# A change to a kernel

A Trainium2 kernel in Tile for eight cores. Each change is traced through the code before it is run; then its result is given, and at the end why.

## The inputs

From the reference program:

~~~python
kernel_name = 'mk_seq_preln_d1_jaxref_r4_85541d'
_drawn_inputs = setup_float32
def setup_float32(seed: int=0):
    np.random.seed(seed)
    _w = jnp.asarray
    def _L0_attn_setup():
        import jax, jax.numpy as jnp
        import numpy as np
        B, T, D, H = (64, 128, 256, 256)
        key = jax.random.key(0)
        k1, k2, k3 = jax.random.split(key, 3)
        scale = 0.02
        return {'x': jax.random.normal(k1, (B, T, D), dtype=jnp.float32), 'Wi': jax.random.normal(k2, (H, D), dtype=jnp.float32) * scale, 'bi': jnp.zeros((H,), dtype=jnp.float32), 'Wh': jax.random.normal(k3, (H, H), dtype=jnp.float32) * scale, 'bh': jnp.zeros((H,), dtype=jnp.float32)}
    _L0_attn_in = _L0_attn_setup()
    def _L0_ffn_setup():
        import jax, jax.numpy as jnp
        import numpy as np
        B, T, D = (4, 512, 256)
        H, DH, E, SEL = (8, 64, 5, 2)
        def _topk_mask(logits, k):
            _, idx = jax.lax.top_k(logits, k)
            return jnp.sum(jax.nn.one_hot(idx, logits.shape[-1], dtype=logits.dtype), axis=-2)
        key = jax.random.key(0)
        ks = jax.random.split(key, 7)
        s = 0.02
        x = jax.random.normal(ks[0], (B, T, D), dtype=jnp.float32)
        Wq = jax.random.normal(ks[1], (D, H * DH), dtype=jnp.float32) * s
        Wk = jax.random.normal(ks[2], (D, H * DH), dtype=jnp.float32) * s
        Ws = jax.random.normal(ks[3], (D, H * E), dtype=jnp.float32) * s
        Wd = jax.random.normal(ks[4], (D, H * E), dtype=jnp.float32) * s
        Wv = jax.random.normal(ks[5], (E, D, DH), dtype=jnp.float32) * s
        Wo = jax.random.normal(ks[6], (E, DH, D), dtype=jnp.float32) * s
        return {'x': x, 'Wq': Wq, 'Wk': Wk, 'Ws': Ws, 'Wd': Wd, 'Wv': Wv, 'Wo': Wo}
    _L0_ffn_in = _L0_ffn_setup()
    _d = {'L0_attn_x': _L0_attn_in['x'], 'L0_attn_Wi': _L0_attn_in['Wi'], 'L0_attn_bi': _L0_attn_in['bi'], 'L0_attn_Wh': _L0_attn_in['Wh'], 'L0_attn_bh': _L0_attn_in['bh'], 'L0_ffn_Wq': _L0_ffn_in['Wq'], 'L0_ffn_Wk': _L0_ffn_in['Wk'], 'L0_ffn_Ws': _L0_ffn_in['Ws'], 'L0_ffn_Wd': _L0_ffn_in['Wd'], 'L0_ffn_Wv': _L0_ffn_in['Wv'], 'L0_ffn_Wo': _L0_ffn_in['Wo']}
    _x0 = _d['L0_attn_x']
    _d['L0_attn_x'] = jax.random.normal(jax.random.fold_in(jax.random.key(0), 1), (2, 2048, 256), dtype=_x0.dtype)
    del _x0
    return _d
def setup_float32(seed=0):
    import zlib
    import numpy as np
    out = dict(_drawn_inputs(seed))
    spreads = {'L0_attn_bi': (0.0, 0.1), 'L0_attn_bh': (0.0, 0.1)}
    factors = {'L0_ffn_Wq': 8.0,
     'L0_ffn_Wk': 8.0,
     'L0_ffn_Ws': 7.448,
     'L0_ffn_Wd': 5.795,
     'L0_ffn_Wv': 2.752,
     'L0_ffn_Wo': 2.773}
    for name, (base, spread) in spreads.items():
        noise = np.random.default_rng([zlib.crc32(name.encode()), seed]).standard_normal(out[name].shape)
        drawn = base * np.exp(spread * noise) if base else spread * noise
        out[name] = jnp.asarray(drawn.astype(out[name].dtype))
    for name, factor in factors.items():
        out[name] = (out[name] * factor).astype(out[name].dtype)
    return out
def setup_inputs():
    return {k: jnp.asarray(v).astype(jnp.bfloat16) for k, v in setup_float32(0).items()}
~~~

## The kernel

This version passes the check below. Parts that the changes do not touch are left out, as marked.

~~~python
import ml_dtypes
import numpy as np
import concourse.bass as bass
from concourse import mybir
ACT = mybir.ActivationFunctionType
OP = mybir.AluOpType
AX = mybir.AxisListType
ET = mybir.EngineType
F32 = mybir.dt.float32
I32 = mybir.dt.int32
BF = mybir.dt.bfloat16
NH = 8
ROUNDS = 8
# ... lines 14 to 21 stand in the diff
RING = 14
def input_shard_spec():
    return {}
def exact_path(tc, ins, out):
    nc = tc.nc
    V, S, G, P = nc.vector, nc.scalar, nc.gpsimd, nc.tensor
    bf = ml_dtypes.bfloat16
    identf_d = nc.inline_tensor(np.eye(128, dtype=np.float32), name="fb_ident_f")
    identb_d = nc.inline_tensor(np.eye(128).astype(bf), name="fb_ident_b")
    xf = ins["L0_attn_x"][:, :, :].rearrange("b t d -> (b t) d")
    of = out[:, :, :].rearrange("b t d -> (b t) d")
# ... lines 33 to 36 left out
    ):
        identf = k.tile([128, 128], F32, name="f_identf")
        identb = k.tile([128, 128], BF, name="f_identb")
        nc.sync.dma_start(out=identf[:], in_=identf_d[:, :])
# ... lines 41 to 60 left out
        wo = k.tile([128, 3, 256], BF, name="f_wo")
        wof = ins["L0_ffn_Wo"][:, :, :].rearrange("e k d -> (e k) d")
        nc.sync.dma_start(out=wo[:, 0:2, :], in_=wof[0:256, :].rearrange("(a p) d -> p a d", p=128))
        nc.sync.dma_start(out=wo[0:64, 2, :], in_=wof[256:320, :])
# ... lines 65 to 67 left out
        with nc.allow_non_contiguous_dma("bias vectors"):
            for i, n in enumerate(("L0_attn_bi", "L0_attn_bh")):
                nc.sync.dma_start(out=bb[:, i, :], in_=ins[n][:].rearrange("(a p) -> p a", p=128))
        V.tensor_tensor(bias[:], bb[:, 0, :], bb[:, 1, :], OP.add)
        def layer_norm(dst, src):
# ... lines 73 to 77 left out
            S.activation(rs[:], mv[:, 1:2], ACT.Sqrt, bias=eps[:, 0:1])
            V.reciprocal(rs[:], rs[:])
            V.tensor_scalar(dst, src, mv[:, 0:1], rs[:, 0:1], OP.subtract, OP.mult)
        with tc.psum_pool(name="fp", bufs=1) as ps:
            for i, n in enumerate(("L0_attn_Wi", "L0_attn_Wh")):
# ... lines 83 to 85 left out
                for a in range(2):
                    for b in range(2):
                        P.transpose(m[:, b, a * 128:(a + 1) * 128], wb[:, a, b * 128:(b + 1) * 128], identb[:])
                V.tensor_copy(wT[:, i], m[:])
            with tc.For_i(0, 16, 1) as n:
                for b in range(2):
                    xt = t.tile([128, 256], BF, name="f_xt")
                    xv = ins["L0_attn_x"][b, :, :].rearrange("(n p) d -> n p d", p=128)
                    nc.sync.dma_start(out=xt[:], in_=xv[bass.ds(n, 1), :, :].squeeze(0))
# ... lines 95 to 97 left out
                    for a in range(2):
                        P.transpose(tr[:, a, :], xn[:, a * 128:(a + 1) * 128], identf[:])
# ... lines 100 to 102 left out
                    for mm in range(2):
                        for a in range(2):
                            P.matmul(xi[:, mm, :], wT[:, 0, a, mm * 128:(mm + 1) * 128], xT[:, a, :],
                                     start=a == 0, stop=a == 1)
                    for mm in range(2):
                        V.tensor_scalar(H[:, mm, b, bass.ds(n * 128, 128)], xi[:, mm, :], bias[:, mm:mm + 1], None,
                                        OP.add)
# ... lines 110 to 112 left out
            with tc.For_i(0, 256, 1) as i:
                xin = t.tile([128, 2, 2, 8], F32, name="f_xin")
                V.tensor_copy(xin[:], H[:, :, :, bass.ds(i * 8, 8)])
                for u in range(8):
                    r = ps.tile([128, 2, 2], F32, name="f_r")
                    for mm in range(2):
                        for j in range(2):
                            P.matmul(r[:, mm, :], wT[:, 1, j, mm * 128:(mm + 1) * 128], hc[:, j, :],
                                     start=j == 0, stop=j == 1)
                    V.tensor_tensor(hz[:], r[:], xin[:, :, :, u], OP.add)
                    S.activation(hc[:], hz[:], ACT.Tanh)
                    V.tensor_copy(xin[:, :, :, u], hc[:])
                V.tensor_copy(H[:, :, :, bass.ds(i * 8, 8)], xin[:])
            with tc.For_i(0, 16, 1) as n:
                for b in range(2):
                    xt = t.tile([128, 256], BF, name="f_xt")
                    xv = ins["L0_attn_x"][b, :, :].rearrange("(n p) d -> n p d", p=128)
                    nc.sync.dma_start(out=xt[:], in_=xv[bass.ds(n, 1), :, :].squeeze(0))
# ... lines 131 to 133 left out
                    for a in range(2):
                        P.transpose(tr[:, a, :], hs[:, a, :], identf[:])
                    x2 = t.tile([128, 256], F32, name="f_x2")
                    V.tensor_tensor(x2[:], tr[:].rearrange("p a b -> p (a b)"), xt[:], OP.add)
# ... lines 138 to 142 left out
                    for a in range(2):
                        P.transpose(tr2[:, a, :], xn[:, a * 128:(a + 1) * 128], identf[:])
# ... lines 145 to 148 left out
                    for p in range(4):
                        for which, dst in ((0, QT), (1, KT)):
                            m = ps.tile([128, 128], F32, name="f_xi")
                            c0 = which * 512 + p * 128
                            for a in range(2):
                                P.matmul(m[:], wq[:, a, c0:c0 + 128], xTb[:, a, :], start=a == 0, stop=a == 1)
                            V.tensor_copy(dst[:, p, bass.ds(n * 128 + b * 2048, 128)], m[:])
                    lg = ps.tile([128, 80], F32, name="f_m")
                    for a in range(2):
                        P.matmul(lg[:], xT[:, a, :], wg[:, a, :], start=a == 0, stop=a == 1)
                    gl = t.tile([128, 16, 5], F32, name="f_gl")
                    V.tensor_copy(gl[:].rearrange("p g e -> p (g e)"), lg[:])
                    cmp = t.tile([128, 16, 5, 5], F32, name="f_cmp")
                    V.memset(cmp[:], 0.0)
                    for e in range(5):
                        ge = gl[:, :, e:e + 1]
                        if e > 0:
                            V.tensor_tensor(cmp[:, :, e, 0:e], gl[:, :, 0:e], ge.to_broadcast([128, 16, e]), OP.is_ge)
                        if e < 4:
                            V.tensor_tensor(cmp[:, :, e, e + 1:5], gl[:, :, e + 1:5],
                                            ge.to_broadcast([128, 16, 4 - e]), OP.is_gt)
                    mk = t.tile([128, 16, 5], F32, name="f_mk")
                    V.tensor_reduce(mk[:], cmp[:], AX.X, OP.add)
# ... lines 172 to 175 left out
                    S.activation(sg[:], gl[:, 0:8, :], ACT.Tanh, scale=0.5)
                    V.tensor_scalar(sg[:], sg[:], 1.0, 0.5, OP.add, OP.mult)
# ... lines 178 to 181 left out
                    xvs = t.tile([128, 5, 64], F32, name="f_xvs")
# ... lines 183 to 193 left out
        ):
            with tc.For_i(0, 16, 1) as n:
                for b in range(2):
# ... lines 197 to 204 left out
                    for h in range(8):
# ... lines 206 to 226 left out
                        at = t.tile([128, 64], F32, name="f_at")
# ... lines 228 to 236 left out
                    gT = t.tile([128, 3, 128], BF, name="f_gT")
# ... lines 238 to 249 left out
def kernel(tc, ins, outs):
    nc = tc.nc
    x, out = ins["L0_attn_x"], outs[0]
    V, S, G, P = nc.vector, nc.scalar, nc.gpsimd, nc.tensor
# ... lines 254 to 261 left out
    ):
# ... lines 263 to 270 left out
        def misctile(shape, dt=F32):
            return miscp.tile(shape, dt, name="misc", tag="misc")
        def acctile(shape):
            return accp.tile(shape, F32, name="acc", tag="acc")
# ... lines 275 to 301 left out
        S.dma_start(out=identb[:], in_=identb_d[:, :])
        S.dma_start(out=wi[:], in_=ins["L0_attn_Wi"][:, :].rearrange("(a p) d -> p a d", p=128))
        S.dma_start(out=wh[:], in_=ins["L0_attn_Wh"][:, :].rearrange("(a p) d -> p a d", p=128))
        G.dma_start(out=b2[0:1, :], in_=ins["L0_attn_bi"][:].unsqueeze(0))
        G.dma_start(out=b2[1:2, :], in_=ins["L0_attn_bh"][:].unsqueeze(0))
        S.dma_start(out=wqk[:, :, 0:512], in_=ins["L0_ffn_Wq"][:, :].rearrange("(a p) d -> p a d", p=128))
        S.dma_start(out=wqk[:, :, 512:1024], in_=ins["L0_ffn_Wk"][:, :].rearrange("(a p) d -> p a d", p=128))
# ... lines 309 to 313 left out
        G.dma_start(out=wvg[:, :, 320:360], in_=ins["L0_ffn_Ws"][:, :].rearrange("(a p) d -> p a d", p=128))
        G.dma_start(out=wvg[:, :, 360:400], in_=ins["L0_ffn_Wd"][:, :].rearrange("(a p) d -> p a d", p=128))
        wo = w.tile([128, 3, 256], BF, name="wo")
        wof = ins["L0_ffn_Wo"][:, :, :].rearrange("e k d -> (e k) d")
        G.dma_start(out=wo[:, 0:2, :], in_=wof[0:256, :].rearrange("(a p) d -> p a d", p=128))
        G.dma_start(out=wo[0:64, 2, :], in_=wof[256:320, :])
# ... lines 320 to 337 left out
        identf = w.tile([128, 128], F32, name="identf")
# ... lines 339 to 352 left out
        wvc = w.tile([128, 2, 320], BF, name="wvc")
# ... lines 354 to 384 left out
        S.activation(rs1[:], mv[:, :, 1], ACT.Sqrt, bias=epsc[:, 0:1])
        S.activation(xf8[:], epsc[:], ACT.Tanh)
# ... lines 387 to 389 left out
        V.tensor_tensor(rs1[0:NH, 4:5], rs1[0:NH, 4:5], hf[:], OP.mult)
# ... lines 391 to 394 left out
        trs = [etile(b, [128, 2, 136]) for b in (4, 5, "M", "X")]
        V.tensor_scalar(xnh[:], xhalo[:], mv[0:NH, 4, 0:1], rs1[0:NH, 4:5], OP.subtract, OP.mult)
        def xhat_a(g):
            c0, c1 = COLS[g]
            V.tensor_scalar(xn[:, g, :], xo[:, g, :], mv[:, g, 0:1], rs1[:, g:g + 1], OP.subtract, OP.mult)
            tr = trs[g]
            for dk in range(2):
                o = 0
                if g == 0:
                    o = NH
                    P.transpose(tr[:, dk, 0:NH], xnh[:, dk * 128:(dk + 1) * 128], identf[0:NH, 0:NH])
                P.transpose(tr[:, dk, o:o + 128], xn[:, g, dk * 128:(dk + 1) * 128], identf[:])
            S.copy(xhi[:, :, c0:c1], tr[:, :, 0:c1 - c0])
# ... lines 408 to 412 left out
        def fill(g):
# ... lines 414 to 416 left out
            R.append(r)
            for i, xx in enumerate((xhi, xlo)):
                for mm in range(2):
                    ms = slice(mm * 128, (mm + 1) * 128)
                    if i == 0:
                        P.matmul(r[:, mm, 0:n], b2[:, ms], fl2[:, c0:c1], start=mm == 0, stop=False,
                                 skip_group_check=True)
                    for dk in range(2):
                        P.matmul(r[:, mm, 0:n], wiT[:, dk, ms], xx[:, dk, c0:c1], start=False,
                                 stop=i == 1 and dk == 1, skip_group_check=True)
# ... lines 427 to 430 left out
        def tanh_step(k, g):
# ... lines 432 to 435 left out
            if k == 1:
                S.activation(d[:, :, 1 + c0:1 + c1], r[:, :, 0:n], ACT.Tanh)
                return
            cur = hof(k)
            S.activation(cur[:, :, c0:c1], r[:, :, 0:n], ACT.Tanh)
# ... lines 441 to 443 left out
        def mm_step(k, g):
# ... lines 445 to 447 left out
            for mm in range(2):
                for j in range(2):
                    P.matmul(R[g][:, mm, 0:n], whT[:, j, mm * 128:(mm + 1) * 128], d[:, j, c0:c1],
                             start=False, stop=j == 1, skip_group_check=True)
# ... lines 452 to 474 left out
        for i in range(2):
            G.tensor_tensor(wsq[:], wqk[:, :, i * 512:(i + 1) * 512], wqk[:, :, i * 512:(i + 1) * 512], OP.mult)
            f = 256
            while f >= 1:
                dst = wsq[:, :, 0:f] if f > 1 else nsq[:, i, :].unsqueeze(2)
                G.tensor_tensor(dst, wsq[:, :, 0:f], wsq[:, :, f:2 * f], OP.add)
                f //= 2
        x2b = w.tile([128, 2, 512], BF, name="x2b")
# ... lines 483 to 487 left out
        xvb = w.tile([128, 4, 320], BF, name="xvb")
# ... lines 489 to 495 left out
        okw = w.tile([128, 1], F32, name="okw")
        nrm = [None]
        def norm0():
            nrm[0] = etile(5, [128, 4])
            P.matmul(nrm[0][:], onesf[:], nsq[:].rearrange("p a b -> p (a b)"), start=True, stop=True)
        norm_ops = [
            norm0,
            lambda: V.tensor_copy(nr[:], nrm[0][:]),
            lambda: V.tensor_tensor(nr[:, 0:2], nr[:, 0:4:2], nr[:, 1:4:2], OP.add),
            lambda: V.tensor_tensor(nr[:, 0:1], nr[:, 0:1], nr[:, 1:2], OP.mult),
            lambda: V.tensor_scalar(okw[:], nr[:, 0:1], QK_MAX * QK_MAX, None, OP.is_le),
            lambda: V.tensor_scalar(onesf[:], onesf[:], okw[:, 0:1], None, OP.mult),
        ]
        for k in range(2, ROUNDS):
            for g in range(4):
                tanh_step(k, g)
                if norm_ops and k >= 6 and g > 0:
                    norm_ops.pop(0)()
                if evq and g == 2:
                    center_ev(*evq.pop(0))
                mm_step(k, g)
                if pieces and g in (0, 2):
                    bank, a, part, lo, hi_, fin = pieces.pop(0)
# ... lines 519 to 521 left out
                    if fin:
                        evq.append((cm[0], a, part))
        q0, k0, stt = etile(4, [128, 512]), etile(5, [128, 512]), etile("M", [128, 4, 2])
        xvs = []
        lg = acctile([128, 4, 80])
        def logits(q):
            for dk in range(2):
                P.matmul(lg[:, q, :], x2f[:, dk, q * 128:(q + 1) * 128], wgc[:, dk, :],
                         start=dk == 0, stop=dk == 1)
        for g in range(4):
            c = slice(g * 128, g * 128 + 128)
            tanh_step(ROUNDS, g)
            hs = hof(ROUNDS)[:, :, NH + g * 128:NH + g * 128 + 128]
            V.tensor_tensor(x2b[:, :, c], xT[:, :, c], hs, OP.add)
            G.tensor_tensor(x2f[:, :, c], xT[:, :, c], hs, OP.add)
            for which, dst in ((0, q0), (1, k0)):
                for dk in range(2):
                    P.matmul(dst[:, c], wqkc[:, dk, which * 512:which * 512 + 128], x2b[:, dk, c],
                             start=dk == 0, stop=dk == 1)
# ... lines 541 to 552 stand in the diff
        for g in range(4):
            for dk in range(2):
                P.matmul(stt[:, g, 1:2], sq[:, dk, g * 128:g * 128 + 128], mean1[:], start=False,
                         stop=dk == 1, skip_group_check=True)
# ... lines 557 to 574 stand in the diff
            V.tensor_tensor(diag[:, h2 * 2:h2 * 2 + 2, :], identf[:].unsqueeze(1).to_broadcast([128, 2, 128]),
                            rst[:, h2 * 2:h2 * 2 + 2].unsqueeze(2).to_broadcast([128, 2, 128]), OP.mult)
        gl = [w.tile([128, 32, 5], F32, name=f"gl{i}") for i in range(2)]
        gls = w.tile([128, 4, 40], F32, name="gls")
        cmp = w.tile([128, 4, 32, 5], BF, name="cmp")
        c2 = w.tile([128, 2, 32, 5], BF, name="c2")
        rank = [w.tile([128, 32, 5], BF, name=f"rank{i}") for i in range(2)]
        rsth = w.tile([128, 4], F32, name="rsth")
        th = w.tile([128, 4, 40], F32, name="th")
        wv = w.tile([128, 4, 8, 5], BF, name="wv")
        mo_mask = w.tile([128, 4, 40], BF, name="mo_mask")
        def rank_ops(i):
            g_ = gl[i]
            def op(e, lo, hi_, cop):
                n = hi_ - lo
                dst = cmp[:, lo:hi_, :, e].rearrange("p a g -> p g a")
                src = g_[:, :, lo:hi_] if cop == OP.is_ge else g_[:, :, lo + 1:hi_ + 1]
                return lambda: V.tensor_tensor(dst, src, g_[:, :, e:e + 1].to_broadcast([128, 32, n]), cop)
            ops = [op(e, 0, e, OP.is_ge) for e in range(1, 5)] + [op(e, e, 4, OP.is_gt) for e in range(4)]
            ops.append(lambda: V.tensor_tensor(c2[:], cmp[:, 0:2], cmp[:, 2:4], OP.add))
            ops.append(lambda: V.tensor_tensor(rank[i][:], c2[:, 0], c2[:, 1], OP.add))
# ... lines 596 to 610 stand in the diff
                                   rank[0][:].rearrange("p (q g) e -> p q (g e)", q=4), 2.0, th[:],
                                   OP.is_lt, OP.mult)
        def gates_o():
            for f in rank_ops(1):
                f()
            V.tensor_scalar(mo_mask[:], rank[1][:].rearrange("p (q g) e -> p q (g e)", q=4), 2.0, None, OP.is_lt)
        def qk_mm(dst, which, p):
            for dk in range(2):
                P.matmul(dst, wqkc[:, dk, which * 512 + p * 128:which * 512 + p * 128 + 128], x2b[:, dk, :],
                         start=dk == 0, stop=dk == 1)
        for h2 in range(2):
            c = slice(h2 * 256, h2 * 256 + 256)
            bc = etile(h2, [128, 256])
# ... lines 624 to 635 stand in the diff
            c.__exit__(None, None, None)
        ew_cm.__exit__(None, None, None)
        sc_cms = [tc.psum_pool(name=f"sc{i}", bufs=1) for i in range(3)]
        scps = [c.__enter__() for c in sc_cms]
        nsc = [0]
        def sctile(i=None):
            if i is None:
                i = (0, 2)[nsc[0] % 2]
                nsc[0] += 1
            return scps[i].tile([128, 2, 512], F32, name=f"sc{i}", tag="sc")
# ... lines 646 to 649 left out
        t2_cm = tc.sbuf_pool(name="t2", bufs=2, reuse_waits="tile")
        t2 = t2_cm.__enter__()
# ... lines 652 to 655 left out
        oall = [w.tile([128, 8, n], BF, name=f"oall{i}") for i, n in enumerate((512, 256, 258))]
        krem = [[w.tile([128, 2, 512], BF, name=f"krem{i}_{j}") for j in range(3)] for i in range(2)]
        vrem = [[w.tile([128, 4, 4, 65], BF, name=f"vrem{i}_{j}") for j in range(3)] for i in range(2)]
        ofin = [w.tile([128, 2, 256], BF, name=f"ofin{i}") for i in range(2)]
        olast = w.tile([128, 258], BF, name="olast")
        G.memset(olast[:, 256:258], 1.0)
        with tc.collective(replica_groups=ALL8, sems=7,
                           shared_outs=[t[:] for t in kall + vall + oall]) as cc:
            def gather(i, dst, src):
                inc = cc.remote_dma_broadcast_einops(
                    dst[:], src, remote_sem=cc.sems[i], repeat="R p f -> S R p f" if i < 4 else "R p f -> S p R f")
# ... lines 667 to 672 left out
            tiles = [(p, ps, 0, half) for p in range(4) for ps in range(2) for half in range(2)]
            tiles += [(p, ps, j, half) for (p, ps) in chunks[:-1] for j in range(1, 4) for half in range(2)]
            tiles += [(3, 1, j, qt) for qt in ("a", "b") for j in range(1, 4)]
            prob = {}
            def qk(p, ps, j, half):
                kt_ = kown[:, p, :] if j == 0 else krem[p // 2][j - 1][:, p % 2, :]
                t = sctile()
                if half in ("a", "b"):
                    q0_ = ps * 256 + (128 if half == "b" else 0)
                    for kt in range(4):
                        for hh in range(2):
                            b = hh * 64
                            P.matmul(t[:, hh, kt * 128:(kt + 1) * 128], kt_[b:b + 64, kt * 128:(kt + 1) * 128],
                                     qT[b:b + 64, p, q0_:q0_ + 128], start=True, stop=True)
                for k2 in range(2 if half in (0, 1) else 0):
                    kt = half * 2 + k2
                    for hh in range(2):
                        b = hh * 64
                        P.matmul(t[:, hh, k2 * 256:(k2 + 1) * 256], kt_[b:b + 64, kt * 128:(kt + 1) * 128],
                                 qT[b:b + 64, p, ps * 256:(ps + 1) * 256], start=True, stop=True)
                pt = (opool if j == 0 else ppool).tile([128, 2, 512], BF, name="po" if j == 0 else "pt")
                S.activation(pt[:], t[:], ACT.Exp, scale=0.125)
                prob[(p, ps, j, half)] = pt
            wvx = {}
            def gv_expand(hh, q):
                t = t2.tile([128, 4, 5, 64], BF, name="wvx", bufs=6)
                G.tensor_copy(t[:], wv[:, q, hh * 4:hh * 4 + 4, :].unsqueeze(3).to_broadcast([128, 4, 5, 64]))
                wvx[(hh, q)] = t
            def gv_mul(hh, q, direct=False):
                pr = t2.tile([128, 4, 5, 64], BF, name="pr", bufs=4)
                xb = xvb[:, q, :].rearrange("p (e k) -> p e k", e=5).unsqueeze(1).to_broadcast([128, 4, 5, 64])
                wb = wv[:, q, hh * 4:hh * 4 + 4, :].unsqueeze(3).to_broadcast([128, 4, 5, 64])
                V.tensor_tensor(pr[:], xb, wb if direct else wvx[(hh, q)][:], OP.mult)
                wvx[(hh, q, "p")] = pr
            vps = {}
            def gv_sum(hh, q):
                if hh not in vps:
                    vps[hh] = sctile(1)
                pr = wvx[(hh, q, "p")]
                o = vps[hh][:, q // 2, (q % 2) * 256:(q % 2) * 256 + 256]
                first = (q // 2, hh) not in vps
                vps[(q // 2, hh)] = True
                for e in range(5):
                    P.matmul(o.rearrange("p (h k) -> p h k", h=4), identb[:], pr[:, :, e, :],
                             start=first and e == 0, stop=e == 4, skip_group_check=True)
            def gv_ev(hh, u, eng):
                dst = vown[hh][:, u * 2:u * 2 + 2, :, 0:64]
                src = vps[hh][:, u, :].rearrange("p (q h k) -> p q h k", q=2, h=4)
                (S.copy if eng is S else V.tensor_copy)(dst, src)
            Gs = [w.tile([128, 2, 320], F32, name=f"G{i}") for i in range(2)]
            oacc = {}
            npair = [0]
            accs = {}
            def pair(n):
                k = npair[0]
                npair[0] += 1
                if k < 3 or k % 2 == 0:
# ... lines 730 to 744 stand in the diff
                    parts = [(hh, pt[:, hh, kt * 128:(kt + 1) * 128], kt) for kt in range(4)]
                else:
# ... lines 747 to 752 stand in the diff
                                 stop=last and n >= len(parts) - 2, skip_group_check=True)
                if hh == 1:
                    prob.pop((p, ps, j, half))
                if last:
                    if j == 0:
                        t = w.tile([128, 4, 65], F32, name=f"oacc{p}{ps}")
                        oacc[(p, ps)] = t
                        V.tensor_copy(t[:], accs[0][0])
                        V.scalar_tensor_tensor(t[:], accs[0][1], 1e-30, t[:], OP.add, OP.add)
                    elif tail:
                        combine_tail(0 if half == "a" else 1)
                    else:
                        combine(p, ps)
            sched = []
            tails = {}
            def combine(p, ps):
                at = t2.tile([128, 4, 65], F32, name="at")
                V.tensor_tensor(at[:], accs[0][0], oacc[(p, ps)][:], OP.add)
                V.tensor_tensor(at[:], accs[0][1], at[:], OP.add)
                rc = t2.tile([128, 2, 2, 1], F32, name="rc")
                rcv = rc[:].rearrange("p a b c -> p (a b) c")
                V.reciprocal(rcv, at[:, :, 64:65])
                mo = t2.tile([128, 2, 2, 5], F32, name="mo")
                mk = mo_mask[:, ps * 2:ps * 2 + 2, p * 10:p * 10 + 10].rearrange("p q (h e) -> p h q e", h=2)
                V.tensor_tensor(mo[:], mk, rc[:].to_broadcast([128, 2, 2, 5]), OP.mult)
                T = t2.tile([128, 4, 5, 64], BF, name="T")
                Tv = T[:].rearrange("p (h q) e k -> p h (q e k)", h=2)
                gv = Gs[ps][:].rearrange("p q f -> p (q f)")
                if p < 3:
                    V.tensor_tensor(T[:], at[:, :, 0:64].unsqueeze(2).to_broadcast([128, 4, 5, 64]),
                                    mo[:].rearrange("p h q e -> p (h q) e").unsqueeze(3).to_broadcast([128, 4, 5, 64]),
                                    OP.mult)
                    if p == 0:
                        G.tensor_tensor(gv, Tv[:, 0], Tv[:, 1], OP.add)
                    else:
                        G.tensor_tensor(gv, gv, Tv[:, 0], OP.add)
                        d = gbs[ps][:].rearrange("p q f -> p (q f)") if p == 2 else gv
                        G.tensor_tensor(d, gv, Tv[:, 1], OP.add)
                    V.tensor_copy(rsum[:, p * 2 + ps, :].unsqueeze(2), at[:, :, 64:65])
                    return
                V.tensor_tensor(T[:], at[:, :, 0:64].unsqueeze(2).to_broadcast([128, 4, 5, 64]),
# ... lines 794 to 806 stand in the diff
                V.tensor_tensor(mo[:], mo_mask[:, 2 + qt, 30:40].rearrange("p (h e) -> p h e", h=2),
                                rc[:].to_broadcast([128, 2, 5]), OP.mult)
                T = t2.tile([128, 4, 5, 64], BF, name="T")
                for hh in range(2):
                    V.tensor_tensor(T[:, hh * 2 + qt], at[:, hh, 0:64].unsqueeze(1).to_broadcast([128, 5, 64]),
# ... lines 812 to 820 stand in the diff
            def t_sum(m, src, first, last):
                for c in range(3):
                    n = 128 if c < 2 else 64
                    P.matmul(m[0:n, c, :], src[:, c * 128:c * 128 + n], identb[:], start=first and c == 0, stop=last,
                             skip_group_check=True)
# ... lines 826 to 850 stand in the diff
                    gather(5 + qt, oall[1 + qt], ofin[1][:, 0, :] if qt == 0 else olast[:])
                    nc.sync.dma_start(out=of[1, :, :, qt, :], in_=oall[1 + qt][:, :, 0:256])
                elif qt == 1:
                    gather(4, oall[0], ofin[0][:].rearrange("p a b -> p (a b)"))
                    for q_ in range(2):
                        nc.sync.dma_start(out=of[0, :, :, q_, :],
                                          in_=oall[0][:].rearrange("p r (q d) -> p r q d", q=2)[:, :, q_, :])
            xrow = w.tile([128, 4, 256], F32, name="xrow")
# ... lines 859 to 875 stand in the diff
                        P.transpose(m[:, q, dk * 128:(dk + 1) * 128], x2f[:, dk, c:c + 128], identf[:])
                V.tensor_copy(xrow[:, h2 * 2:h2 * 2 + 2, :], m[:])
            def kq_mm(p):
                t = sctile(1)
                for which in (1, 0):
                    qk_mm(t[:, which, :], which, p)
                return t
            kqt = {}
            junk = w.tile([1, 1], BF, name="junk")
            def after(t):
                G.tensor_copy(junk[:], t)
# ... lines 887 to 942 stand in the diff
            mids = {1: lambda: x_rows(0), 2: lambda: x_rows(1), 3: state_check}
            units = [t + (hh,) for t in tiles for hh in range(2)]
            base = 32
            done = [0]
            def pv_next():
                k = done[0]
                done[0] += 1
                pv(*units[k])
# ... lines 951 to 981 stand in the diff
            V.tensor_reduce(vmin[:], vote[:], AX.X, OP.min)
            bad = w.tile([1, 1], I32, name="bad")
            V.tensor_scalar(bad[:], vmin[:], 127.5, None, OP.is_lt)
            redo = nc.values_load(bad[0:1, 0:1], min_val=0, max_val=1)
        dr_cm.__exit__(None, None, None)
        t2_cm.__exit__(None, None, None)
        own_cm.__exit__(None, None, None)
        pp_cm.__exit__(None, None, None)
# ... lines 990 to 995 left out
~~~

## The check

Each version is built for the chip and then run in the instruction-level simulator with its race detector on. The run must end, and the outputs must be finite and agree with the reference within bounds. A version can fail by a data race, a semaphore race, a deadlock, NaN or inf, wrong values, a read of memory that it has not written, or a refusal by the build. The simulator fills memory that was never written with NaN and refuses most reads of bytes that still belong to an earlier tile. Tile gives a tile its slot at its first write; tiles of one tag take their slots in the order in which the code first writes them, while other ready work may be reordered; a deadlock over slots is found when the kernel is built.

## Change 1, to the kernel above

~~~diff
--- before.py
+++ after.py
@@ -14,8 +14,8 @@
 NBF = 5
 COLS = ((0, 136), (136, 264), (264, 392), (392, 520))
 ALL8 = [list(range(8))]
-PV_AT = 12
-PV_RATE = 2.5
+PV_EARLY = {12: 2, 13: 4, 15: 6, 16: 8}
+PV_AT = 17
 H_TOL = 2e-3
 SUM_LO, SUM_HI = 1e-25, 1e30
 QK_MAX = 5120.0
@@ -541,12 +541,12 @@
             for dk in range(2):
                 P.matmul(stt[:, g, 0:1], x2b[:, dk, c], mean1[:], start=g == 0 and dk == 0,
                          stop=dk == 1, skip_group_check=True)
+        def xv_mm(g):
             xv = etile(g, [128, 320])
             xvs.append(xv)
             for dk in range(2):
-                P.matmul(xv[:], x2b[:, dk, c], wvc[:, dk, :], start=dk == 0, stop=dk == 1)
-            if g > 0:
-                logits(g - 1)
+                P.matmul(xv[:], x2b[:, dk, g * 128:g * 128 + 128], wvc[:, dk, :], start=dk == 0, stop=dk == 1)
+        xv_mm(0)
         for h2 in range(2):
             c = slice(h2 * 256, h2 * 256 + 256)
             V.tensor_tensor(sq[:, :, c], x2b[:, :, c], x2b[:, :, c], OP.mult)
@@ -557,18 +557,18 @@
         hdif = w.tile([128, 2, 512], F32, name="hdif")
         G.tensor_tensor(hdif[:], hof(ROUNDS)[:, :, NH:], hof(ROUNDS - 1)[:, :, NH:], OP.subtract)
         S.activation(xf8[:], epsc[:], ACT.Sqrt)
-        for q in range(2):
-            S.copy(xvb[:, q, :], xvs[q][:])
-        logits(3)
+        for g in (1, 2, 3):
+            xv_mm(g)
+        logits(0)
         v2 = ew.tile([128, 4], F32, name="v2")
         S.activation(v2[:], stt[:, :, 0], ACT.Square)
-        S.copy(xvb[:, 2, :], xvs[2][:])
+        S.copy(xvb[:, 0, :], xvs[0][:])
         V.scalar_tensor_tensor(v2[:], stt[:, :, 1], 1e-5, v2[:], OP.add, OP.subtract)
         V.tensor_scalar(v2[:], v2[:], 1e-5, None, OP.max)
         rst = w.tile([128, 4], F32, name="rst")
-        V.tensor_copy(xvb[:, 3, :], xvs[3][:])
         S.activation(rst[:], v2[:], ACT.Sqrt)
         V.reciprocal(rst[:], rst[:])
+        S.copy(xvb[:, 1, :], xvs[1][:])
         S.activation(xf8[:], epsc[:], ACT.Exp)
         diag = ew.tile([128, 4, 128], F32, name="diag")
         for h2 in range(2):
@@ -596,15 +596,12 @@
             return ops
         def gl_view(i):
             return gl[i][:].rearrange("p (q g) e -> p q (g e)", q=4)
-        V.tensor_copy(gl_view(0), lg[:, :, 0:40])
-        G.tensor_tensor(gls[:], gl_view(0), rst[:].unsqueeze(2).to_broadcast([128, 4, 40]), OP.mult)
-        G.tensor_scalar(rsth[:], rst[:], 0.5, None, OP.mult)
-        r0 = rank_ops(0)
-        for _ in range(5):
-            r0.pop(0)()
         def gates_v():
+            S.activation(th[:], gls[:], ACT.Tanh, scale=0.5)
+            S.copy(gl_view(1), lg[:, :, 40:80])
             for f in r0:
                 f()
+            qk_ev(1, 1, kqt[1][:, 1, :])
             V.scalar_tensor_tensor(th[:], th[:], 1.0, rsth[:].unsqueeze(2).to_broadcast([128, 4, 40]),
                                    OP.add, OP.mult)
             V.scalar_tensor_tensor(wv[:].rearrange("p q h e -> p q (h e)"),
@@ -624,12 +621,20 @@
             P.matmul(bc[:], onesf[:], diag[:, h2 * 2:h2 * 2 + 2, :].rearrange("p a b -> p (a b)"),
                      start=True, stop=True)
             S.copy(rbc[:, c], bc[:])
-        S.activation(th[:], gls[:], ACT.Tanh, scale=0.5)
-        S.copy(gl_view(1), lg[:, :, 40:80])
+        for q in (1, 2, 3):
+            logits(q)
+        S.copy(xvb[:, 2, :], xvs[2][:])
+        V.tensor_copy(xvb[:, 3, :], xvs[3][:])
         for h2 in range(2):
             c = slice(h2 * 256, h2 * 256 + 256)
             V.tensor_tensor(qT[:, 0, c], q0[:, c], rbc[:, c], OP.mult)
             V.tensor_tensor(kown[:, 0, c], k0[:, c], rbc[:, c], OP.mult)
+        V.tensor_copy(gl_view(0), lg[:, :, 0:40])
+        G.tensor_tensor(gls[:], gl_view(0), rst[:].unsqueeze(2).to_broadcast([128, 4, 40]), OP.mult)
+        G.tensor_scalar(rsth[:], rst[:], 0.5, None, OP.mult)
+        r0 = rank_ops(0)
+        for _ in range(5):
+            r0.pop(0)()
         def qk_ev(p, which, t):
             V.tensor_tensor((qT if which == 0 else kown)[:, p, :], t, rbc[:], OP.mult)
         for c in reversed(ep_cms):
@@ -730,15 +735,24 @@
                     return acctile([128, n, 65])[:], misctile([128, n, 65])[:]
                 t = sctile(1)
                 return tuple(t[:, r, 0:n * 65].rearrange("p (n k) -> p n k", k=65) for r in range(2))
-            def idle_bank():
-                return sctile(1)[:, 0, :] if npair[0] % 2 else acctile([128, 512])[:]
+            def idle_pair():
+                if npair[0] % 2:
+                    t = sctile(1)
+                    return t[:, 0, :], t[:, 1, :]
+                return acctile([128, 512])[:], misctile([128, 512])[:]
             def pv(p, ps, j, half, hh):
                 pt = prob[(p, ps, j, half)]
                 tail = half in ("a", "b")
                 first = hh == 0 and j <= 1 and (tail or half == 0)
                 last = hh == 1 and j in (0, 3) and (tail or half == 1)
-                if first:
-                    accs[0] = pair(2 if tail else 4)
+                if first and tail:
+                    accs[0] = (sctile(1)[:, 0, 0:130].rearrange("p (n k) -> p n k", k=65) if half == "a"
+                               else acctile([128, 2, 65])[:],)
+                    qt = 0 if half == "a" else 1
+                    P.matmul(accs[0][0], identf[:], oacc[(3, 1)][:].rearrange("p (h q) k -> p h q k", h=2)[:, :, qt],
+                             start=True, stop=False, skip_group_check=True)
+                elif first:
+                    accs[0] = pair(4)
                 h = 2 * p + hh
                 vt = vown[h // 4] if j == 0 else vrem[h // 4][j - 1]
                 if tail:
@@ -747,6 +761,10 @@
                     parts = [(hh * 2 + qt, pt[:, hh, k2 * 256 + qt * 128:k2 * 256 + qt * 128 + 128], half * 2 + k2)
                              for k2 in range(2) for qt in range(2)]
                 for n, (o, lhs, kt) in enumerate(parts):
+                    if tail:
+                        P.matmul(accs[0][0][:, o, :], lhs, vt[:, kt, h % 4, :], start=False, stop=last and n == 3,
+                                 skip_group_check=True)
+                        continue
                     for r in range(2):
                         rows = slice(r * 64, r * 64 + 64)
                         P.matmul(accs[0][r][:, o, :], lhs[rows], vt[rows, kt, h % 4, :], start=first and n == 0,
@@ -794,13 +812,9 @@
                                 mo[:].rearrange("p h q e -> p (h q) e").unsqueeze(3).to_broadcast([128, 4, 5, 64]),
                                 OP.mult)
                 V.tensor_copy(rsum[:, p * 2 + ps, :].unsqueeze(2), at[:, :, 64:65])
-                sched.append((stage_a, (0, 0, T)))
-                sched.append((stage_a, (0, 1, T)))
+                sched.append(T)
             def combine_tail(qt):
-                at = t2.tile([128, 2, 65], F32, name="att")
-                V.tensor_tensor(at[:], accs[0][0], oacc[(3, 1)][:].rearrange("p (h q) k -> p h q k", h=2)[:, :, qt],
-                                OP.add)
-                V.tensor_tensor(at[:], accs[0][1], at[:], OP.add)
+                at = accs[0][0]
                 rc = t2.tile([128, 2, 1], F32, name="rct")
                 V.reciprocal(rc[:], at[:, :, 64:65])
                 mo = t2.tile([128, 2, 5], F32, name="mot")
@@ -812,9 +826,8 @@
                                     mo[:, hh, :].unsqueeze(2).to_broadcast([128, 5, 64]), OP.mult)
                 V.tensor_copy(rsum[:, 7, qt * 2:qt * 2 + 2].unsqueeze(2), at[:, :, 64:65])
                 tails[qt] = T
-                if qt == 1:
-                    sum_check()
-            gTs = [w.tile([128, 2, 3, 128], BF, name=f"gT{i}") for i in range(2)]
+            gTa = [[w.tile([128, 2, 128], BF, name=f"gTa{i}{q}") for q in range(2)] for i in range(2)]
+            gTb = [[w.tile([64, 128], BF, name=f"gTb{i}{q}") for q in range(2)] for i in range(2)]
             gbs = [w.tile([128, 2, 320], BF, name=f"gb{i}") for i in range(2)]
             of = out[:, :, :].rearrange("b t d -> (b t) d").rearrange("(r s q p) d -> s p r q d", r=8, s=2, q=2, p=128)
             mg = {}
@@ -826,25 +839,21 @@
             def stage_g(qt):
                 mg[qt] = sctile()[:, 0, 0:384].rearrange("p (a b) -> p a b", a=3)
                 t_sum(mg[qt], gbs[1][:, qt, :], True, False)
-            def stage_a(arg):
-                ps, qt, T = arg
-                if ps == 0:
-                    m = idle_bank()[:, 0:384].rearrange("p (a b) -> p a b", a=3)
-                    t_sum(m, gbs[0][:, qt, :], True, False)
-                else:
-                    m = mg[qt]
+            def stage_a(ps, qt, T, m):
                 for hh in range(2):
                     t_sum(m, T[:, hh * 2 + qt].rearrange("p e k -> p (e k)"), False, hh == 1)
-                ev = V.tensor_copy if ps == 0 else S.copy
-                ev(gTs[ps][:, qt, 0:2, :], m[:, 0:2, :])
-                ev = S.copy if ps == 1 and qt == 0 else V.tensor_copy
-                ev(gTs[ps][0:64, qt, 2, :], m[0:64, 2, :])
-            def stage_b(arg):
-                ps, qt = arg
-                o = (idle_bank() if ps == 0 else sctile()[:, 0, :])[:, 0:256]
+                (V.tensor_copy if ps == 0 else S.copy)(gTa[ps][qt][:], m[:, 0:2, :])
+                V.tensor_copy(gTb[ps][qt][:], m[0:64, 2, :])
+            def stage_a0(T):
+                banks = idle_pair()
+                for qt in range(2):
+                    m = banks[qt][:, 0:384].rearrange("p (a b) -> p a b", a=3)
+                    t_sum(m, gbs[0][:, qt, :], True, False)
+                    stage_a(0, qt, T, m)
+            def stage_b(ps, qt, o):
                 for c in range(3):
-                    n = 128 if c < 2 else 64
-                    P.matmul(o, gTs[ps][0:n, qt, c, :], wo[0:n, c, :], start=c == 0, stop=c == 2)
+                    lhs = gTa[ps][qt][:, c, :] if c < 2 else gTb[ps][qt][:]
+                    P.matmul(o, lhs, wo[0:128 if c < 2 else 64, c, :], start=c == 0, stop=c == 2)
                 dst = olast[:, 0:256] if ps == 1 and qt == 1 else ofin[ps][:, qt, :]
                 V.tensor_tensor(dst, o, xrow[:, ps * 2 + qt, :], OP.add)
                 if ps == 1:
@@ -859,17 +868,22 @@
             rsum = w.tile([128, 8, 4], F32, name="rsum")
             hmax = w.tile([128, 1], F32, name="hmax")
             okr = w.tile([128, 8, 4], F32, name="okr")
-            ok1 = w.tile([128, 1], F32, name="ok1")
+            okr2 = w.tile([128, 8, 4], F32, name="okr2")
             def state_check():
                 V.tensor_reduce(hmax[:], hdif[:].rearrange("p a b -> p (a b)"), AX.X, OP.max, apply_absolute_value=True)
                 V.scalar_tensor_tensor(okw[:], hmax[:], H_TOL, okw[:], OP.is_le, OP.mult)
             def sum_check():
-                V.tensor_scalar(okr[:], rsum[:], SUM_LO, None, OP.is_ge)
-                V.scalar_tensor_tensor(okr[:], rsum[:], SUM_HI, okr[:], OP.is_le, OP.mult)
-                V.tensor_reduce(ok1[:], okr[:].rearrange("p a b -> p (a b)"), AX.X, OP.min)
-                V.tensor_tensor(olast[:, 256:257], ok1[:], okw[:], OP.mult)
+                G.tensor_scalar(okr[:], rsum[:], SUM_LO, None, OP.is_ge)
+                G.tensor_scalar(okr2[:], rsum[:], SUM_HI, None, OP.is_le)
+                G.tensor_tensor(okr[:], okr[:], okr2[:], OP.mult)
+                o = okr[:].rearrange("p a b -> p (a b)")
+                f = 16
+                while f >= 1:
+                    G.tensor_tensor(o[:, 0:f], o[:, 0:f], o[:, f:2 * f], OP.mult)
+                    f //= 2
+                G.tensor_tensor(olast[:, 256:257], o[:, 0:1], okw[:], OP.mult)
             def x_rows(h2):
-                m = idle_bank().rearrange("p (a b) -> p a b", a=2)
+                m = idle_pair()[0].rearrange("p (a b) -> p a b", a=2)
                 for q in range(2):
                     for dk in range(2):
                         c = (h2 * 2 + q) * 128
@@ -887,56 +901,62 @@
             def side(i):
                 if i == -1:
                     kqt[1] = kq_mm(1)
-                    qk_ev(1, 1, kqt[1][:, 1, :])
+                    gates_v()
+                    qk_ev(1, 0, kqt[1][:, 0, :])
                     gather(0, kall[0], kown[:, 0:2, :].rearrange("p a b -> p (a b)"))
                     fetch(krem[0], kall[0], "p a b -> p (a b)")
-                    gates_v()
-                    qk_ev(1, 0, kqt[1][:, 0, :])
-                    for hh, q in ((0, 2), (0, 0), (0, 1), (1, 0), (1, 1)):
+                    for hh, q in ((0, 0), (0, 1), (0, 2), (0, 3), (1, 0)):
                         gv_expand(hh, q)
-                    gv_mul(0, 3, True)
-                    for q in (2, 0, 1):
-                        gv_mul(0, q)
                 elif i == 1:
                     kqt[2] = (acctile([128, 512]), misctile([128, 512]))
+                    gv_mul(0, 0)
                     for which in (1, 0):
                         qk_mm(kqt[2][which][:], which, 2)
                         qk_ev(2, which, kqt[2][which][:])
-                elif i == 6:
-                    gv_sum(0, 3)
+                        if which:
+                            gv_mul(0, 1)
+                    gv_mul(0, 2)
+                    gv_mul(0, 3)
                 elif i == 7:
-                    gv_sum(0, 2)
-                    gv_ev(0, 1, S)
                     gv_sum(0, 0)
                     gv_sum(0, 1)
+                elif i == 8:
                     gv_ev(0, 0, S)
+                    kqt[3] = (acctile([128, 512]), misctile([128, 512]))
+                    for which in (1, 0):
+                        qk_mm(kqt[3][which][:], which, 3)
+                elif i == 9:
+                    gv_sum(0, 2)
+                elif i == 10:
+                    gv_sum(0, 3)
+                    gv_mul(1, 0)
+                    gv_ev(0, 1, V)
+                    gv_expand(1, 1)
                     gather(1, vall[0], vown[0][:].rearrange("p a b c -> p (a b c)"))
                     fetch(vrem[0], vall[0], "p a b c -> p (a b c)")
                     gv_expand(1, 2)
                     gv_expand(1, 3)
-                    gv_mul(1, 0)
-                    gv_mul(1, 1)
-                elif i == 8:
-                    kqt[3] = (acctile([128, 512]), misctile([128, 512]))
                     for which in (1, 0):
-                        qk_mm(kqt[3][which][:], which, 3)
                         qk_ev(3, which, kqt[3][which][:])
                     after(vrem[0][2][0:1, 0, 0, 0:1])
                     gather(2, kall[1], kown[:, 2:4, :].rearrange("p a b -> p (a b)"))
                     fetch(krem[1], kall[1], "p a b -> p (a b)")
+                    gv_mul(1, 1)
                     gv_mul(1, 2)
-                elif i in (10, 11):
-                    gv_sum(1, i - 10)
-                    if i == 11:
-                        gv_ev(1, 0, V)
-                        gv_mul(1, 3)
-                elif i in (13, 14):
-                    gv_sum(1, i - 11)
-                    if i == 14:
+                elif i == 12:
+                    gv_sum(1, 0)
+                elif i == 13:
+                    gv_mul(1, 3)
+                elif i == 14:
+                    gv_sum(1, 1)
+                    gv_ev(1, 0, V)
+                elif i in (15, 16):
+                    gv_sum(1, i - 13)
+                    if i == 16:
                         gv_ev(1, 1, V)
-                elif i == 22:
+                elif i == 24:
                     gates_o()
-                elif i == 30:
+                elif i == 28:
                     after(krem[1][2][0:1, 0, 0:1])
                     gather(3, vall[1], vown[1][:].rearrange("p a b c -> p (a b c)"))
                     fetch(vrem[1], vall[1], "p a b c -> p (a b c)")
@@ -951,31 +971,32 @@
                 r, pos = divmod(k - base, 12)
                 if pos == 5 and r in mids:
                     mids[r]()
-                if r == 6 and pos == 9:
-                    for fn, arg in sched:
-                        fn(arg)
+                if r == 6 and pos == 10:
+                    stage_a0(sched[0])
                 if r == 7 and pos == 3:
-                    stage_b((0, 0))
-                    stage_b((0, 1))
+                    for qt, o in enumerate(idle_pair()):
+                        stage_b(0, qt, o[:, 0:256])
             side(-1)
             pos = {t: k for k, t in enumerate(tiles)}
             for i in range(len(tiles)):
                 qk(*tiles[i])
                 side(i)
+                target = PV_EARLY.get(i, 0)
                 if i >= PV_AT:
-                    target = (i - PV_AT + 1) * PV_RATE
-                    while done[0] < target and done[0] < len(units) and pos[units[done[0]][:4]] <= i - 2:
-                        pv_next()
+                    target = 8 + (i - PV_AT + 1) * (len(units) - 8) / (len(tiles) - PV_AT)
+                while done[0] < min(target, len(units)) and pos[units[done[0]][:4]] <= i - 2:
+                    pv_next()
             while done[0] < len(units) - 2:
                 pv_next()
             stage_g(0)
-            stage_a((1, 0, tails[0]))
+            stage_g(1)
             pv_next()
             pv_next()
-            stage_b((1, 0))
-            stage_g(1)
-            stage_a((1, 1, tails[1]))
-            stage_b((1, 1))
+            for qt in range(2):
+                stage_a(1, qt, tails[qt], mg[qt])
+                if qt == 0:
+                    sum_check()
+                stage_b(1, qt, misctile([128, 256])[:] if qt == 0 else sctile(1)[:, 0, 0:256])
             vote = misctile([1, 8])
             P.matmul(vote[:], ones1[:], oall[2][:, :, 256:257].rearrange("p r f -> p (r f)"), start=True, stop=True)
             vmin = w.tile([1, 1], F32, name="vmin")
~~~

### Trace

1. Hunks in order.
 - Constants: `PV_RATE` goes; `PV_EARLY` arrives; `PV_AT = 17`.
 - `xv_mm(g)` takes the xv products out of the g loop (`etile(g)`, `xvs`, `xvb`). Logits move: `logits(0)`, then 1 to 3 after the `rbc` copies (`lg`, tag acc).
 - `gl_view(0)`, `gls`, `rsth` and `r0` move below the qT/kown products. `th` and `gl_view(1)` move into `gates_v`, with `qk_ev(1, 1, ...)`.
 - `idle_bank` becomes `idle_pair`.
 - Tail `pv`: one bank, seeded by an `identf` matmul of `oacc[(3, 1)]`, then 128-row products.
 - `combine` appends T; `combine_tail` reads PSUM directly; `gTs` splits into `gTa` and `gTb`; `stage_a0` is new, and `stage_b` takes its bank as `o`.
 - `sum_check` moves to GpSimd with `okr2`.
 - The `side` schedule, stage positions, pv targets and ending change.

2. `xv_mm`. `xv_mm(0)` runs after the loop that wrote every `x2b` column. `xvs` is appended 0, 1, 2, 3, so `xvs[q]` matches bank q. `bc = etile(h2)` takes tags 0 and 1 again; `S.copy(xvb[:, 0, :], ...)` and `S.copy(xvb[:, 1, :], ...)` stand before it in the code, so both old tiles have their last reader. Tiles 2 and 3 are copied before `for c in reversed(ep_cms)`. All four slices of `xvb` have a writer.

3. Logits. Does a later `start` in the shared `lg` bank hurt an earlier slice? The Trainium skill says that `first_mm` clears bits and not data, and each q group is complete before the next begins. `gl_view(0)` is copied after `logits(3)`. `gl_view(1)` is copied in `gates_v`, called from `side(-1)`; the next `acctile` is in `side(1)`. `lg` lives in accp, which the ep exit does not close.

4. Names. `gates_v` uses `r0`, `qk_ev` and `kqt[1]`; all are bound when `side(-1)` calls it, since `kqt[1] = kq_mm(1)` stands one line above. `r0` has five of its ops popped and the remaining ones run there. `th` is written from `gls` before its V reader. `gather(0, ...)` follows both kown rows: row 0 from the qT/kown loop, row 1 from `qk_ev(1, 1, ...)`.

5. gv order. wvx has 6 buffers: five expands in `side(-1)`, the sixth `(1, 1)` at i=10, and `(1, 2)` then takes the buffer of `(0, 0)`, freed by its mul at i=1. pr has 4: muls (0,0) to (0,3) at i=1; sums (0,0) and (0,1) at 7, (0,2) at 9, (0,3) at 10; then `gv_mul(1, 0)`. `gv_mul(1, 3)` at 13 is used by the sum at 16. `gv_ev(0, 0)` at 8 follows sums 0 and 1; `gv_ev(0, 1)` at 10 follows 2 and 3 and precedes `gather(1, ...)`. `gv_ev(1, 0)` at 14 follows sums at 12 and 14. Every read has its producer.

6. Banks in that stretch. `vps[0]` holds sc 1 from i=7 to 10, `vps[1]` from 12 to 16. `PV_EARLY` allows 2, 4, 6, 8 units at 12, 13, 15, 16: pairs k=0 and 1, which by `k < 3` use acc and misc. `kqt[3]` leaves acc/misc at i=10. Pair 3, the first on sc 1, comes after 16. Pairs 0 and 1 have p=0, so they read `vown[0]`, evacuated by 10.

7. Targets. There are 16+42+6=64 tiles, 128 units. At i=17 the target is 8+120/47≈10.6; at i=40 about 69.3; at 63 it is 128, capped by `<= i - 2` at 124 units. The `while` reaches 126, then two more. At i=25 about 31 units are done and 10 ppool tiles are live, where the older rate peaked near 9. The buffer count of ppool is left out; if it is smaller, the exp waits for older pv work. `gates_o` at 24 precedes the first `combine`, unit 43, near i=30.

8. `idle_pair` parity. At r=1, pair 9 is on sc 1 and `npair` is 10, giving acc/misc. The unused misc tile of `x_rows` is never written and takes no slot. At r=2 `npair` is 11, giving sc 1 while pair 10 holds acc/misc. At r=6, pair 14 holds acc/misc and `npair` is 15: `stage_a0` gets sc 1. `sched[0]` must exist by unit 32+72+10; the older loop over `sched` at pos 9 fed the same gT data, so chunk (3, 0) ends before r=6 does.

9. r=7, pos 3. The tail no longer calls `pair`, so `npair` stays 15, and `idle_pair()` returns `sctile(1)`. Half "a" (units 116 to 121, pos 0 to 5) holds `sctile(1)[:, 0, 0:130]`, and pos 3 is inside it. Is that a slot cycle? The new tile's first write needs the release of the tail tile: units 120 and 121, then `combine_tail(0)`. Those need `prob`, `vrem`, `mo_mask` and a T buffer; none reads what `stage_b(0, ...)` writes. T has two buffers: the T of (3, 0) is released by `stage_a0` at pos 10 of r=6, so no T waits for `stage_b`. Tag order is kept (stage_a0 tile, tail tile, stage_b tile), and the pv work, being ready, may go ahead of the blocked matmuls. This costs time rather than a cycle, as long as blocked matmuls are not put into the queue first.

10. Tail arithmetic. The `identf` matmul is F32 by F32, output [128,2,65] in 520 bytes of one bank. `start=True` clears, sets bits and overwrites; the rest use `start=False`. The `qt` slice of "p (h q) k" gives o = hh, matching `parts`. `last and n == 3` is the fourth kt. `accs[0]` has one element, and the tail reaches only `combine_tail`. Each V op there has at most one PSUM input.

11. Ending. `stage_g(0)` and `stage_g(1)` take sc 0 and 2 alternately, so the open groups sit in different banks. `tails[1]` exists after the last `pv_next()`. `stage_b` uses misc and sc 1, both released by then. `gTb` has 64 partitions, matching `wo[0:64, 2, :]`. `stage_a0` fills two banks of one tile, read by V bank by bank.

12. `sum_check`. All operands are SBUF. `rsum` rows 0 to 6 come from `combine`, row 7 from both tails. Folding f=16..1 covers 32 values of 0 or 1, equal to a minimum. In-place halves do not overlap the second input, and each Q7 core stays in its partitions. `olast` column 256 is written before `gather(6, ...)`.

13. Weighing. The riskiest access is step 9's sc 1 tile inside half "a"; it closes because `combine_tail(0)` depends on nothing behind `stage_b`. A slot deadlock at build is the remaining danger; the values appear right. The forecast is a pass.

Verdict before the run: it passes the check (chance of passing: 70 in 100).

### Result

The version deadlocked.

~~~text
concourse.bass_interp.DeadlockException: Deadlock detected!
Tile sc1_2434 (needed by I-2435, InstMatmult from kernel.py::856) is waiting for a slot of tag 'sc' of pool 'sc1' (bufs=1); all of that tag's slots are held by sc1_2405.
If the tiles on a line above must be live at the same time, raise bufs= for their tag or give some of them another tag.
Core 0, ins I-2436, InstMatmult from kernel.py::856 deadlocked waiting for instruction I-2435, InstMatmult from kernel.py::856 to start in instruction I-2436
Core 0, ins I-2437, InstMatmult from kernel.py::856 deadlocked waiting for instruction I-2436, InstMatmult from kernel.py::856 to start in instruction I-2437
Core 0, ins I-2438, InstTensorTensor from kernel.py::858 deadlocked waiting for instruction I-2437, InstMatmult from kernel.py::856 to complete in instruction I-2438
Core 0, ins I-2439, InstMatmult from kernel.py::856 deadlocked waiting for instruction I-2438, InstTensorTensor from kernel.py::858 to complete in instruction I-2439
Core 0, ins I-2440, InstMatmult from kernel.py::856 deadlocked waiting for instruction I-2438, InstTensorTensor from kernel.py::858 to complete in instruction I-2440
Core 0, ins I-2442, InstTensorTensor from kernel.py::858 deadlocked waiting for instruction I-24
~~~

## Trying a fix

The message says that sc1_2434, wanted by the stage_b matmul I-2435 (line 856), waits for the only 'sc' slot of sc1, held by sc1_2405. Units 116 to 121 are tail "a", whose accumulator the change put on sctile(1). At r == 7, pos == 3, unit 119 is done, npair is 15, and idle_pair() returns sctile(1) again. The holder still needs units 120 and 121 and combine_tail(0), all later in the code than stage_b. Step 9 saw the overlap but relied on those matmuls passing the blocked ones. idle_pair's parity no longer describes occupancy, because the tail skips pair. The repair can supply two idle banks: pair 14 left acc and misc at unit 115, and tail "b" takes acc only at unit 122. Naming them keeps the stage's position.

~~~diff
--- before.py
+++ after.py
@@ -975,5 +975,5 @@
                     stage_a0(sched[0])
                 if r == 7 and pos == 3:
-                    for qt, o in enumerate(idle_pair()):
+                    for qt, o in enumerate((acctile([128, 256]), misctile([128, 256]))):
                         stage_b(0, qt, o[:, 0:256])
             side(-1)
~~~

Both stage_b outputs now wait only for combine after unit 115, and their additions release acc before tail "b" at unit 122 and misc before stage_b(1, 0, ...). At r == 1, 2 and 6 the parity of idle_pair still picks the free pair. No tile or byte is added, since both tags already exist. What remains is a fault hidden behind the deadlock, such as a race in the moved schedule or a wrong value; none shows in the printed lines. Chance of passing: 85 in 100.

The patched version passed the check.

The run confirms that the deadlock goes once `stage_b(0, ...)` takes acc and misc; the patched version was not run on a chip. The patch cures the fault and gives up no part of the change: position and two separate banks stay. The only ordering it brings is the slot waits on acc and misc; tail "b", for one, now takes acc after the addition of `stage_b(0, 0, ...)`. Two sentences of the try need care. The wait for `combine` is only the wait for the slots, and the matmuls still wait for `gTa` and `gTb` as well. Two tiles now stand where one stood, so it is slots and bytes that are not added. The unit numbers and `npair` 15 assume eight entries in `chunks`, a left-out line. The printed lines show no other call of `idle_pair` that needs mending.

## Why change 1 failed

The deciding rule comes from the message: with one buffer, a second tile of a tag waits until the first is released. Here that release lies later in the code than the second tile's first write. The message does not say which edge kept the later work from going ahead; the build shows only that it did not go ahead.

Before the change, the tail's `pair(2)` raised the count to 16, so `idle_bank` chose acc while sc1 held the tail.

On a chip. The build stops while the instructions are being ordered, so no program exists and nothing reaches a chip.

The trace in hindsight. Step 9 found the exact place and then dismissed the overlap with "the pv work, being ready, may go ahead of the blocked matmuls", adding "as long as blocked matmuls are not put into the queue first". That condition carried the verdict, and no printed line met it. That other work may be reordered does not show that units 120 and 121 could go ahead of the blocked matmuls here. Step 13 repeated the closure, saying that `combine_tail(0)` "depends on nothing behind `stage_b`", which looks only at data.

The code showed the warning. The removed line `accs[0] = pair(2 if tail else 4)` advanced the count that `idle_bank` tested. Step 9 noted that the tail no longer calls `pair`, but did not ask what that call had protected. The patched version names the banks there and leaves nothing to the count.

The counts in steps 7 and 9 (124 units at the cap, units 116 to 121, `npair` 15) hold on recount, given eight chunks.

To carry over. When a change stops calling a helper that also advances a counter choosing banks, recompute that choice at every later use. If it lands on a one-buffer tag whose current tile still has uses later in the code, expect a deadlock if anything, such as an engine that issues in the order written, keeps those later uses behind the new tile's first write; do not rely on reordering without ruling that out.
